# A change to a kernel

A Trainium2 kernel in raw Bass. Each change is traced through the code before it is run; then its result is given, and at the end why.

## The inputs

From the reference program:

~~~python
kernel_name = 'mk_xattn_ffn_d1_seqx_r8_0a059a'
~~~

The reference program's inputs, by name, type and shape:

~~~text
x: float32 [4, 256, 256]
ctx_1024: float32 [4, 256, 128]
L0_xattn_in_proj_w: float32 [256, 128]
L0_xattn_conv_w: float32 [256, 4]
L0_xattn_conv_b: float32 [256]
L0_xattn_x_proj_w: float32 [40, 256]
L0_xattn_dt_proj_w: float32 [256, 8]
L0_xattn_dt_proj_b: float32 [256]
L0_xattn_A_log: float32 [256, 16]
L0_xattn_D: float32 [256]
L0_ffn_Wg: float32 [256, 8]
L0_ffn_w1: float32 [8, 256, 1024]
L0_ffn_w2: float32 [8, 1024, 256]
~~~

## The kernel

This version passes the check below. Parts that the changes do not touch are left out, as marked.

~~~python
from contextlib import ExitStack
import numpy as np
import concourse.bass as bass
from concourse import mybir
F32 = mybir.dt.float32
F32R = mybir.dt.float32r
BF16 = mybir.dt.bfloat16
U32 = mybir.dt.uint32
ALU = mybir.AluOpType
ACT = mybir.ActivationFunctionType
AX = mybir.AxisListType
P = 128
B, L, DM = 4, 256, 256
DC = 128
DI, DS, TAPS, DR = 256, 16, 4, 8
EC = DI // P
T = B * L
TILES = T // P
HALVES = 2
HT = T // HALVES
HTILES = HT // P
HB = B // HALVES
NE, TOPK, DFF = 8, 2, 1024
CAP = (5 * T * TOPK // NE + 3) // 4
SLOTS = NE * CAP
ET = (CAP + P - 1) // P
EROWS = [min(P, CAP - t * P) for t in range(ET)]
FC = DFF // P
KC = DM // P
ROW = DM + 2
NROWS = T * TOPK
DROPPED = 8192.0
EPS = 1e-5
CB, DTB, DSK, ALOG, NCH = 0, 1, 2, 3, 3 + DS
CID, CTRI, CDST = 0, P, 2 * P
CIOTA = CDST + TILES * TOPK
NCONST = CIOTA + NE
BC = 2 * DS
XPC = 3 * BC + DR
WP = 4
FP = FC // WP
RING = 4
SUMS = 2
AHEAD = RING + 1
PROJ, DELTA, ZTURN, TURN, LOGIT, COUNT = 3, 5, 8, 2, 4, 9
SILU = RING + 1
def halves(hb):
    return slice(hb * HT, (hb + 1) * HT)
def build(nc, x, ctx_t, inproj_t, xproj_t, dtproj_t, conv_w, chan, wg, w1, w2, consts, sel, out):
    xe_dram = nc.dram_tensor("expert_rows", [SLOTS, ROW], F32, kind="Internal").ap()
    res_dram = nc.dram_tensor("result_rows", [NROWS, DM], F32, kind="Internal").ap()
    last_dram = nc.dram_tensor("last_rows", [T, DM], F32, kind="Internal").ap()
    with ExitStack() as ctx:
        def alloc(stack, name, shape, dt=F32):
            return stack.enter_context(nc.sbuf_tensor(name, shape, dt))
        def sb(name, shape, dt=F32):
            return alloc(ctx, name, shape, dt)
        cst = sb("cst", [P, NCONST])
# ... lines 59 to 62 left out
        w1raw = sb("w1raw", [P, KC, DFF])
        w2raw = sb("w2raw", [P, FC, DM])
        w1hi = sb("w1hi", [P, KC, DFF], F32R)
        w1lo = sb("w1lo", [P, KC, DFF], F32R)
# ... lines 67 to 92 left out
        multi = sb("multi", [P, TILES, NE], BF16)
        pos = sb("pos", [P, TILES, TOPK])
        slot = sb("slot", [P, TILES, TOPK])
        sloti = sb("sloti", [P, TILES, TOPK], U32)
        gates = sb("gates", [P, NE * ET, 1])
        dst = sb("dst", [P, NE * ET, 1], U32)
        scan_mem = ExitStack()
        def sm(name, shape, dt=F32):
            return alloc(scan_mem, name, shape, dt)
        xnat = sm("xnat", [P, TILES, DM])
        zst = sm("zst", [P, TILES, DM])
        xrow = sm("xrow", [P, TILES, TOPK, ROW])
        inps = sm("inps", [P, DI])
        cwb = sm("cwb", [P, TAPS, DI])
        ctxs = sm("ctxs", [P, T])
        xps = sm("xps", [P, EC, XPC])
        dtps = sm("dtps", [3 * BC + DR, DI])
        dtlo = sm("dtlo", [3 * BC + DR, T])
        u = sm("u", [P, EC, T])
        delta = sm("delta", [P, EC, T])
# ... lines 113 to 116 left out
        spr = [sm(f"spr{i}", [P, EC, HT]) for i in range(HALVES)]
        bsb = [sm(f"bsb{i}", [P, HT]) for i in range(RING)]
        dbu = [sm(f"dbu{i}", [P, EC, HT]) for i in range(RING)]
        da = [sm(f"da{i}", [P, EC, HT]) for i in range(RING)]
        h = [sm(f"h{i}", [P, EC, HT]) for i in range(RING)]
        hc = [sm(f"hc{i}", [P, EC, HT]) for i in range(2)]
        zs = w2raw
        spe, spl = [hc[0], w1raw[:, 0, :]], [dbu[0], w1raw[:, 1, :]]
        spe[1], spl[1] = [a.rearrange("p (c t) -> p c t", c=EC) for a in (spe[1], spl[1])]
        xnt = spr[0]
        scan_mem.close()
        w2hi = sb("w2hi", [P, FC, DM], F32R)
        w2lo = sb("w2lo", [P, FC, DM], F32R)
        xe = sb("xe", [P, ET, ROW])
        xthi = sb("xthi", [P, KC, SLOTS], F32R)
        xtlo = sb("xtlo", [P, KC, SLOTS], F32R)
        hthi = sb("hthi", [P, FC, CAP], F32R)
        htlo = sb("htlo", [P, FC, CAP], F32R)
        eot = sb("eot", [P, KC, CAP])
        eo = sb("eo", [P, ET, DM])
        resl = sb("resl", [P, TOPK, TILES, DM])
        lastl = sb("lastl", [P, TILES, DM])
        over = sb("over", [P, ET, 1])
        lastd = sb("lastd", [P, ET, 1], U32)
        ps = ctx.enter_context(nc.psum_tensor("ps", [P, 8, HT], F32))
        y = ps[:, 0:2, :].rearrange("p b (t e) -> p (b t) e", e=DI)
        WORK, CBANK, BBANK = 2, 4, 6
        PBANK, DBANK = [BBANK, WORK], [WORK, WORK + 1, WORK + 1, WORK]
        s = {n: ctx.enter_context(nc.semaphore(n)) for n in (
            "ctx_in0 ctx_in1 inp_in x_in small_in sel_in w1_in w2_in xe_in fill_made xe_filled res_filled "
            "z_stats z_rstd z_scale zs_done zt_psum zt_done wg_psum wg_done "
            "cw_in ch_in cw_done conv_psum u_done xp_psum dtlo_done hi_done stack_done "
            "dt_psum sp_abs sp_exp sp_relu sp_sum sp_ln delta_done du_done a_exp a_done "
            "b_psum first_dbu b_done c_psum da_done scan_done dbu_done mult_done ysum_done "
            "y_half y_used x1_done ln_var ln_rstd ln_scale xn_done xt_psum xt_done lg_psum lg_done top_sub top_exp "
            "multi_done pos_psum pos_done gates_done slots_done scattered "
            "w1hi_done w1lo_done w2hi_done w2lo_done xet_psum xthi_done xtlo_done meta_done "
            "h_psum hthi_done htlo_done o_psum o_done r_psum r_act r_dve res_out "
            "res_in0 res_in1 last_in0 last_in1 last_in2 last_in3 last_out last_dst part_done sum_done out_done dve_step").split()}
        block = ctx.enter_context(nc.Block())
        @block.sync
        def _(sp):
            sp.dma_start(inps[:], inproj_t).then_inc(s["inp_in"], 16)
            for hb in range(HALVES):
                sp.dma_start(ctxs[:, halves(hb)], ctx_t[:, halves(hb)]).then_inc(s[f"ctx_in{hb}"], 16)
            sp.dma_start(xnat[:], x).then_inc(s["x_in"], 16)
            sp.dma_start(cst[:], consts).then_inc(s["small_in"], 16)
            sp.dma_start(dtps[3 * BC:3 * BC + DR, :], dtproj_t).then_inc(s["small_in"], 16)
            sp.dma_start(wgs[:], wg).then_inc(s["small_in"], 16)
            sp.dma_start(sels[:], sel).then_inc(s["sel_in"], 16)
            sp.wait_ge(s["fill_made"], 1)
            sp.dma_start(xe_dram.rearrange("(t p) r -> p t r", p=P),
                         fill[:, None, :].to_broadcast([P, SLOTS // P, ROW])).then_inc(s["xe_filled"], 16)
            sp.dma_start(res_dram.rearrange("(t p) r -> p t r", p=P),
                         fill[:, None, 0:DM].to_broadcast([P, NROWS // P, DM])).then_inc(s["res_filled"], 16)
            sp.dma_start(last_dram.rearrange("(t p) r -> p t r", p=P),
                         fill[:, None, 0:DM].to_broadcast([P, TILES, DM])).then_inc(s["res_filled"], 16)
            sp.wait_ge(s["zt_psum"], TILES // 2)
            sp.dma_start(w2raw[:], w2[0]).then_inc(s["w2_in"], 16)
            sp.wait_ge(s["delta_done"], EC * HALVES)
            sp.dma_start(w1raw[:], w1[0]).then_inc(s["w1_in"], 16)
            def rows_in(e):
                sp.dma_start(xe[:, 0:2, :], xe_dram[e * CAP:e * CAP + 2 * P].rearrange("(t p) r -> p t r", p=P)).then_inc(s["xe_in"], 16)
                sp.dma_start(xe[0:EROWS[2], 2, :], xe_dram[e * CAP + 2 * P:(e + 1) * CAP]).then_inc(s["xe_in"], 16)
            sp.wait_ge(s["scattered"], 16 * TILES * TOPK)
            rows_in(0)
            for e in range(1, NE):
                sp.wait_ge(s["w1hi_done"], WP * e)
                sp.wait_ge(s["w1lo_done"], WP * e)
                sp.dma_start(w1raw[:], w1[e]).then_inc(s["w1_in"], 16)
                sp.wait_ge(s["xet_psum"], e)
                sp.wait_ge(s["meta_done"], 2 * e)
                rows_in(e)
                sp.wait_ge(s["w2hi_done"], WP * e)
                sp.wait_ge(s["w2lo_done"], WP * e)
                sp.dma_start(w2raw[:], w2[e]).then_inc(s["w2_in"], 16)
            sp.wait_ge(s["res_out"], 16 * (NE - 1) * ET)
            for q in range(2):
                for k in range(TOPK):
                    rows = res_dram[k * T + q * HT:k * T + (q + 1) * HT]
                    sp.dma_start(resl[:, k, 4 * q:4 * q + 4, :], rows.rearrange("(t p) d -> p t d", p=P)
                                 ).then_inc(s[f"res_in{q}"], 16)
            sp.wait_ge(s["last_out"], 16 * ET)
            for q in range(4):
                sp.dma_start(lastl[:, 2 * q:2 * q + 2, :],
                             last_dram[q * 2 * P:(q + 1) * 2 * P].rearrange("(t p) d -> p t d", p=P)
                             ).then_inc(s[f"last_in{q}"], 16)
            for q in range(4):
                sp.wait_ge(s["sum_done"], q + 1)
                sp.dma_start(out[q * 2 * P:(q + 1) * 2 * P].rearrange("(t p) d -> p t d", p=P),
                             x1[:, 2 * q:2 * q + 2, :]).then_inc(s["out_done"], 16)
            sp.wait_ge(s["out_done"], 64)
        @block.gpsimd
        def _(pool):
# ... lines 211 to 219 left out
            def max_plus_exp(hb):
                for c in range(EC):
                    pool.wait_ge(s["sp_relu"], hb * EC + c + 1)
                    pool.wait_ge(s["sp_exp"], hb * EC + c + 1)
                    nc.gpsimd.tensor_tensor(spr[hb][:, c, :], spr[hb][:, c, :], spe[hb][:, c, :], ALU.add
                                            ).then_inc(s["sp_sum"], 1)
            def delta_u(hb, chunks):
                for c in chunks:
                    pool.wait_ge(s["delta_done"], EC * hb + c + 1)
                    nc.gpsimd.tensor_tensor(du[:, c, halves(hb)], delta[:, c, halves(hb)],
                                            u[:, c, halves(hb)], ALU.mult).then_inc(s["du_done"], 1)
            def step(hb, g, r):
                pool.wait_ge(s["b_done"], g + 1)
                pool.wait_ge(s["scan_done"], g + 1)
                nc.gpsimd.tensor_tensor(dbu[r][:], du[:, :, halves(hb)],
                                        bsb[r][:, None, :].to_broadcast([P, EC, HT]), ALU.mult
                                        ).then_inc(s["dbu_done"], 1)
            def steps(hb, lo, hi):
                with pool.Fori(lo, hi) as i:
                    for r in range(RING):
                        step(hb, RING * i + r, r)
            def row_rstd(hb):
                tiles = slice(hb * HTILES, (hb + 1) * HTILES)
                pool.wait_ge(s["ln_var"], hb + 1)
                nc.gpsimd.tensor_tensor(rx[:, tiles], vx[:, tiles], nhalf[:, tiles], ALU.pow
                                        ).then_inc(s["ln_rstd"], 1)
            def send(hb):
                pool.wait_ge(s["gates_done"], hb + 1)
                pool.wait_ge(s["slots_done"], hb + 1)
                for j in range(hb * HTILES, (hb + 1) * HTILES):
                    pool.wait_ge(s["xn_done"], j + 1)
                    for k in range(TOPK):
                        nc.gpsimd.indirect_dma_start(
                            xe_dram, bass.IndirectOffsetOnAxis(ap=sloti[:, j, k:k + 1], axis=0),
                            xrow[:, j, k, :], None, bounds_check=SLOTS - 1, oob_is_err=False
                        ).then_inc(s["scattered"], 16)
            max_plus_exp(0)
            delta_u(0, [0])
            pool.wait_ge(s["du_done"], EC)
            for g in range(1, RING):
                step(0, g, g)
            steps(0, 1, 3)
            max_plus_exp(1)
            steps(0, 3, 4)
            delta_u(1, range(EC))
            pool.wait_ge(s["du_done"], EC * HALVES)
            steps(1, 4, 6)
            row_rstd(0)
            steps(1, 6, 8)
            pool.wait_ge(s["xe_filled"], 16)
            send(0)
            row_rstd(1)
            send(1)
            pool.wait_ge(s["res_filled"], 32)
            def send_results(e):
                last = e == NE - 1
                for t in range(ET):
                    if t < 2:
                        pool.wait_ge(s["r_act"], 2 * e + t + 1)
                    else:
                        pool.wait_ge(s["r_dve"], e + 1)
                    rows = lastd[0:EROWS[t], t, :] if last else dst[0:EROWS[t], e * ET + t, :]
                    if last and t == 0:
                        pool.wait_ge(s["last_dst"], 2)
                    nc.gpsimd.indirect_dma_start(
                        last_dram if last else res_dram, bass.IndirectOffsetOnAxis(ap=rows, axis=0),
                        eo[0:EROWS[t], t, :], None, bounds_check=(T if last else NROWS) - 1, oob_is_err=False
                    ).then_inc(s["last_out" if last else "res_out"], 16)
            for e in range(NE):
                pool.wait_ge(s["w2_in"], 16 * (e + 1))
                for m in range(WP):
                    fs = slice(m * FP, (m + 1) * FP)
                    pool.wait_ge(s["w2hi_done"], WP * e + m + 1)
                    nc.gpsimd.tensor_tensor(w2lo[:, fs, :], w2raw[:, fs, :], w2hi[:, fs, :].bitcast(F32),
                                            ALU.subtract).then_inc(s["w2lo_done"], 1)
                if e >= 1:
                    send_results(e - 1)
            send_results(NE - 1)
        @block.scalar
        def _(act):
            act.dma_start(cwb[:], conv_w[None, :, :].to_broadcast([P, TAPS, DI])).then_inc(s["cw_in"], 16)
            act.dma_start(ch[:], chan).then_inc(s["ch_in"], 16)
            act.dma_start(xps[:], xproj_t).then_inc(s["small_in"], 16)
            def conv_silu(hb):
                for c in range(EC):
                    act.wait_ge(s["conv_psum"], hb * EC + c + 1)
                    nc.scalar.activation(u[:, c, halves(hb)], ps[:, WORK + c, :], ACT.Silu,
                                         bias=ch[:, c, CB:CB + 1]).then_inc(s["u_done"], 1)
# ... lines 308 to 317 left out
            def z_silu(tiles):
                for j in tiles:
                    ins = nc.scalar.activation(zs[:, j, :], xnat[:, j, :], ACT.Silu,
                                               bias=nmz[:, j:j + 1], scale=rz[:, j:j + 1])
                ins.then_inc(s["zs_done"], 1)
# ... lines 323 to 348 left out
            def z_turned(m):
                act.wait_ge(s["zt_psum"], m + 1)
                nc.scalar.activation(zst[:, 2 * m:2 * m + 2, :],
                                     ps[:, WORK + m % 2, :].rearrange("p (j d) -> p j d", j=2), ACT.Copy
                                     ).then_inc(s["zt_done"], 1)
# ... lines 354 to 361 left out
            def b_copies(last):
                while copied[0] <= min(last, HALVES * DS - 1):
                    b_copy(copied[0])
                    copied[0] += 1
# ... lines 366 to 375 left out
            def x1_turned(hb, m):
                act.wait_ge(s["xt_psum"], 2 * hb + m + 1)
                nc.scalar.activation(xnt[:, :, m * 2 * P:(m + 1) * 2 * P],
                                     ps[:, WORK + m, :].rearrange("p (c t) -> p c t", c=KC),
                                     ACT.Copy).then_inc(s["xt_done"], 1)
            def logits_out(hb, m):
                act.wait_ge(s["lg_psum"], 2 * hb + m + 1)
                nc.scalar.activation(lg[:, hb * HTILES + 2 * m:hb * HTILES + 2 * m + 2, :],
                                     ps[:, WORK + m, 0:2 * NE].rearrange("p (t e) -> p t e", e=NE),
                                     ACT.Copy).then_inc(s["lg_done"], 1)
            def counts_out(hb):
                act.wait_ge(s["pos_psum"], hb + 1)
                nc.scalar.activation(cum[:], ps[:, WORK, 0:HTILES * NE].rearrange("p (t e) -> p t e", e=NE),
                                     ACT.Copy).then_inc(s["pos_done"], 1)
            def normalise(j):
                act.wait_ge(s["ln_scale"], j // HTILES + 1)
                nc.scalar.activation(xrow[:, j, :, 0:DM],
                                     x1[:, j:j + 1, :].to_broadcast([P, TOPK, DM]), ACT.Identity,
                                     bias=nmx[:, j:j + 1], scale=rx[:, j:j + 1]).then_inc(s["xn_done"], 1)
            def top_exp(hb):
                act.wait_ge(s["top_sub"], hb + 1)
                tiles = slice(hb * HTILES, (hb + 1) * HTILES)
                nc.scalar.activation(etop[:, tiles, :], etop[:, tiles, :], ACT.Exp).then_inc(s["top_exp"], 1)
            act.wait_ge(s["a_done"], 2)
            for g in range(HALVES * DS):
                if g == 0:
                    b_copies(0)
                decay(g)
                b_copies(g + 2)
                if g == SILU:
# ... lines 406 to 425 left out
                if n == COUNT:
                    counts_out(0)
                if LOGIT + 2 <= n < LOGIT + 2 + HTILES:
                    normalise(n - LOGIT - 2)
                if n == COUNT:
                    top_exp(0)
            z_silu(range(HTILES, TILES))
            nc.scalar.activation(warm[:], nhalf[:], ACT.Exp)
            z_turned(2)
            z_turned(3)
            x1_turned(1, 0)
            x1_turned(1, 1)
            logits_out(1, 0)
            logits_out(1, 1)
            normalise(HTILES)
            normalise(HTILES + 1)
            top_exp(1)
            counts_out(1)
            normalise(HTILES + 2)
            normalise(HTILES + 3)
            def split_w1(e, m):
                cols = slice(m * FP * P, (m + 1) * FP * P)
                act.wait_ge(s["w1_in"], 16 * (e + 1))
                act.wait_ge(s["h_psum"], FC * e)
                nc.scalar.activation(w1hi[:, :, cols], w1raw[:, :, cols], ACT.Copy
                                     ).then_inc(s["w1hi_done"], 1)
            def split_w2(e, m):
                fs = slice(m * FP, (m + 1) * FP)
                act.wait_ge(s["w2_in"], 16 * (e + 1))
                act.wait_ge(s["o_psum"], e)
                nc.scalar.activation(w2hi[:, fs, :], w2raw[:, fs, :], ACT.Copy).then_inc(s["w2hi_done"], 1)
            def rows_hi(e):
                act.wait_ge(s["xet_psum"], e + 1)
                nc.scalar.activation(xthi[:, :, bass.ds(e * CAP, CAP)], ps[:, 6:8, 0:CAP], ACT.Copy
                                     ).then_inc(s["xthi_done"], 1)
            def hidden_hi(e, f):
                act.wait_ge(s["h_psum"], e * FC + f + 1)
                nc.scalar.activation(hthi[:, f, :], ps[:, f % 4, 0:CAP], ACT.Relu).then_inc(s["hthi_done"], 1)
            def gated_rows(e):
                act.wait_ge(s["r_psum"], e + 1)
                act.wait_ge(s["res_out"], 16 * ET * e)
                for t in range(2):
                    nc.scalar.activation(eo[:, t, :], ps[:, 6, t * DM:(t + 1) * DM], ACT.Copy,
                                         scale=gates[:, bass.ds(e * ET + t, 1), 0]).then_inc(s["r_act"], 1)
            def expert(e, first, last):
                for f in range(FC):
                    hidden_hi(e, f)
                    if f < WP:
                        split_w2(e, f)
                    if f == 3 and not first:
                        gated_rows(e - 1)
                if not last:
                    rows_hi(e + 1)
                    for m in range(WP):
                        split_w1(e + 1, m)
                act.wait_ge(s["o_psum"], e + 1)
                nc.scalar.activation(eot[:], ps[:, 4:6, 0:CAP], ACT.Copy).then_inc(s["o_done"], 1)
            for m in range(WP):
                split_w1(0, m)
            rows_hi(0)
            expert(0, True, False)
            with act.Fori(1, NE - 1) as e:
                expert(e, False, False)
            expert(NE - 1, False, True)
            gated_rows(NE - 1)
        @block.tensor
        def _(pe):
# ... lines 493 to 528 left out
            def c_cast(hb, g, n, par):
                pe.wait_ge(s["mult_done"], RING + g - SUMS + 1)
                nc.tensor.matmul(ps[:, CBANK + par, :], sels[:, bass.ds((DS + n) * P, P)],
                                 stack[:, halves(hb)], start=True, stop=True).then_inc(s["c_psum"], 1)
# ... lines 533 to 590 left out
            def step(hb, n, par):
                g = hb * DS + n
                for cast, lead in ((c_cast, 1), (b_cast, AHEAD)):
                    if not isinstance(n, int) or n + lead < DS:
                        cast(hb, g + lead, n + lead, (par + lead) % SUMS)
                    elif hb + 1 < HALVES:
                        cast(hb + 1, g + lead, n + lead - DS, (par + lead) % SUMS)
                if not isinstance(n, int) or n > 0 or hb > 0:
                    if isinstance(n, int) and n == 0:
                        state_sum(g - 1, 1 - par, last=True)
                    else:
                        state_sum(g - 1, 1 - par)
# ... lines 603 to 673 left out
            def split_mm(out_, hi_a, lo_a, hi_b, lo_b, start, stop):
                nc.tensor.matmul(out_, hi_a, hi_b, start=start, stop=False)
                nc.tensor.matmul(out_, hi_a, lo_b, start=False, stop=False)
                return nc.tensor.matmul(out_, lo_a, hi_b, start=False, stop=stop)
            def turn_rows(e):
                pe.wait_ge(s["xe_in"], 32 * (e + 1))
                for c in range(KC):
                    for t in range(ET):
                        ins = nc.tensor.transpose(ps[:, 6 + c, t * P:t * P + EROWS[t]],
                                                  xe[0:EROWS[t], t, c * P:(c + 1) * P],
                                                  cst[0:EROWS[t], CID:CID + EROWS[t]])
                ins.then_inc(s["xet_psum"], 1)
            def turn_results(e):
                pe.wait_ge(s["o_done"], e + 1)
                for t in range(ET):
                    for c in range(KC):
                        ins = nc.tensor.transpose(
                            ps[0:EROWS[t], 6 + t // 2, (t % 2) * DM + c * P:(t % 2) * DM + (c + 1) * P],
                            eot[:, c, t * P:t * P + EROWS[t]], ident)
                ins.then_inc(s["r_psum"], 1)
            def expert(e, first, last):
                pe.wait_ge(s["xthi_done"], e + 1)
                pe.wait_ge(s["xtlo_done"], e + 1)
                slots = bass.ds(e * CAP, CAP)
                for f in range(FC):
                    if f % FP == 0:
                        pe.wait_ge(s["w1hi_done"], WP * e + f // FP + 1)
                        pe.wait_ge(s["w1lo_done"], WP * e + f // FP + 1)
                    if f >= 4:
                        pe.wait_ge(s["htlo_done"], e * FC + f - 3)
                    fs = slice(f * P, (f + 1) * P)
                    for c in range(KC):
                        ins = split_mm(ps[:, f % 4, 0:CAP], w1hi[:, c, fs], w1lo[:, c, fs],
                                       xthi[:, c, slots], xtlo[:, c, slots], c == 0, c == KC - 1)
                    ins.then_inc(s["h_psum"], 1)
                    if f == 1 and not first:
                        turn_results(e - 1)
                if not last:
                    if not first:
                        pe.wait_ge(s["r_act"], 2 * e)
                        pe.wait_ge(s["r_dve"], e)
                    turn_rows(e + 1)
                pe.wait_ge(s["o_done"], e)
                for f in range(FC):
                    if f % FP == 0:
                        pe.wait_ge(s["w2hi_done"], WP * e + f // FP + 1)
                        pe.wait_ge(s["w2lo_done"], WP * e + f // FP + 1)
                    pe.wait_ge(s["htlo_done"], e * FC + f + 1)
                    for c in range(KC):
                        cs = slice(c * P, (c + 1) * P)
                        ins = split_mm(ps[:, 4 + c, 0:CAP], w2hi[:, f, cs], w2lo[:, f, cs],
                                       hthi[:, f, :], htlo[:, f, :], f == 0, f == FC - 1)
                ins.then_inc(s["o_psum"], 1)
            pe.wait_ge(s["scattered"], 16 * TILES * TOPK)
            pe.wait_ge(s["w1hi_done"], WP)
            for _ in range(7):
                nc.tensor.matmul(ps[:, 4, :], w1hi[:, 0, 0:P], w1hi[:, 0, 0:HT], start=True, stop=True)
            turn_rows(0)
            expert(0, True, False)
            with pe.Fori(1, NE - 1) as e:
                expert(e, False, False)
            expert(NE - 1, False, True)
            pe.wait_ge(s["r_act"], 2 * (NE - 1))
            turn_results(NE - 1)
        @block.vector
        def _(dve):
            linked = [0]
            def link(ins):
                linked[0] += 1
                ins.then_inc(s["dve_step"], 1)
                dve.wait_ge(s["dve_step"], linked[0])
            dve.wait_ge(s["inp_in"], 16)
            dve.wait_ge(s["cw_in"], 16)
            nc.vector.tensor_tensor(cwb[:], cwb[:], inps[:, None, :].to_broadcast([P, TAPS, DI]), ALU.mult
                                    ).then_inc(s["cw_done"], 1)
            dve.sem_inc(s["mult_done"], RING)
            for r in range(RING):
                nc.vector.memset(da[r][:].rearrange("p c (b l) -> p (c b) l", l=L)[:, :, 0:1], 0.0
                                 ).then_inc(s["scan_done"], 1)
            dve.wait_ge(s["x_in"], 16)
# ... lines 754 to 758 left out
            link(ins)
            nc.vector.tensor_scalar(vz[:], mvz[:, :, 1], EPS, None, ALU.add).then_inc(s["z_stats"], 1)
            dve.wait_ge(s["z_rstd"], 1)
            nc.vector.scalar_tensor_tensor(out=nmz[:], in0=mvz[:, :, 0], scalar=-1.0, in1=rz[:],
                                           op0=ALU.mult, op1=ALU.mult).then_inc(s["z_scale"], 1)
            dve.wait_ge(s["wg_psum"], 1)
            nc.vector.scalar_tensor_tensor(
                out=wgs[:], in0=ps[:, 0:1, 0:NE].to_broadcast([P, KC, NE]), scalar=-1.0 / DM, in1=wgs[:],
                op0=ALU.mult, op1=ALU.add).then_inc(s["wg_done"], 1)
            def parts(hb):
                cols = halves(hb)
# ... lines 770 to 791 left out
                    nc.vector.tensor_tensor(d, spl[hb][:, c, :], d, ALU.add).then_inc(s["delta_done"], 1)
# ... lines 793 to 816 left out
            def mult(g, r):
                dve.wait_ge(s["scan_done"], g + RING + 1)
                dve.wait_ge(s["c_psum"], g + 1)
                dve.wait_ge(s["ysum_done"], g + 1)
                bank = CBANK + r % SUMS
                nc.vector.tensor_tensor(hc[r % SUMS][:], h[r][:],
                                        ps[:, bank:bank + 1, :].to_broadcast([P, EC, HT]),
                                        ALU.mult).then_inc(s["mult_done"], 1)
            def step(g, r):
                scan(g + 1, (r + 1) % RING)
                mult(g, r)
# ... lines 828 to 831 left out
            def gate_y(hb, m):
                tiles = slice(hb * HTILES + 2 * m, hb * HTILES + 2 * m + 2)
                return nc.vector.tensor_tensor(x1[:, tiles, :], y[:, 2 * m:2 * m + 2, :], zst[:, tiles, :],
                                               ALU.mult)
# ... lines 836 to 839 left out
            def variance(hb):
                tiles = slice(hb * HTILES, (hb + 1) * HTILES)
                dve.wait_ge(s["x1_done"], 2 * hb + 2)
                for j in range(hb * HTILES, (hb + 1) * HTILES):
                    ins = nc.vector.bn_stats(stats[:, j, :], x1[:, j, :])
                link(ins)
                for j in range(hb * HTILES, (hb + 1) * HTILES):
                    ins = nc.vector.bn_aggr(mvx[:, j, :], stats[:, j, :])
                link(ins)
                nc.vector.tensor_scalar(vx[:, tiles], mvx[:, tiles, 1], EPS, None, ALU.add
                                        ).then_inc(s["ln_var"], 1)
# ... lines 851 to 877 left out
            def place(hb):
                tiles = slice(hb * HTILES, (hb + 1) * HTILES)
                dve.wait_ge(s["top_exp"], hb + 1)
                link(nc.vector.tensor_reduce(rsum[:, tiles], etop[:, tiles, :], AX.X, ALU.add))
                link(nc.vector.reciprocal(rsum[:, tiles], rsum[:, tiles]))
                nc.vector.tensor_tensor(xrow[:, tiles, :, DM], etop[:, tiles, 0:TOPK],
                                        rsum[:, tiles, None].to_broadcast([P, HTILES, TOPK]), ALU.mult
                                        ).then_inc(s["gates_done"], 1)
                dve.wait_ge(s["pos_done"], hb + 1)
                link(nc.vector.tensor_tensor(ohc[:, tiles, :, :], oh[:, tiles, :, :],
                                             cum[:, :, None, :].to_broadcast([P, HTILES, TOPK, NE]), ALU.mult))
                link(nc.vector.tensor_reduce(pos[:, tiles, :], ohc[:, tiles, :, :], AX.X, ALU.add))
                link(nc.vector.scalar_tensor_tensor(out=slot[:, tiles, :], in0=topf[:, tiles, :],
                                                    scalar=float(CAP), in1=pos[:, tiles, :],
                                                    op0=ALU.mult, op1=ALU.add))
                link(nc.vector.tensor_scalar(pos[:, tiles, :], pos[:, tiles, :], float(CAP), DROPPED,
                                             ALU.is_ge, ALU.mult))
                nc.vector.tensor_tensor(sloti[:, tiles, :], slot[:, tiles, :], pos[:, tiles, :], ALU.add
                                        ).then_inc(s["slots_done"], 1)
            dve.wait_ge(s["delta_done"], EC)
            nc.vector.tensor_tensor(du[:, 1, halves(0)], delta[:, 1, halves(0)], u[:, 1, halves(0)],
                                    ALU.mult).then_inc(s["du_done"], 1)
            dve.wait_ge(s["du_done"], EC)
            dve.wait_ge(s["b_done"], 1)
            nc.vector.tensor_tensor(dbu[0][:], du[:, :, halves(0)],
                                    bsb[0][:, None, :].to_broadcast([P, EC, HT]), ALU.mult
# ... lines 904 to 924 left out
            choose(0)
            steps(6, 7)
            place(0)
            for r in range(RING - 1):
                step(2 * DS - RING + r, r)
            mult(2 * DS - 1, RING - 1)
            dve.wait_ge(s["zt_done"], 4)
            dve.wait_ge(s["y_half"], HALVES)
            link(gate_y(1, 0))
            add_x(1, 0)
            dve.wait_ge(s["ysum_done"], HALVES * DS + SUMS)
            link(gate_y(1, 1))
            add_x(1, 1)
            variance(1)
            choose(1)
            place(1)
            def low_w1(e, m):
                cols = slice(m * FP * P, (m + 1) * FP * P)
                dve.wait_ge(s["w1hi_done"], WP * e + m + 1)
                nc.vector.tensor_tensor(w1lo[:, :, cols], w1raw[:, :, cols], w1hi[:, :, cols].bitcast(F32),
                                        ALU.subtract).then_inc(s["w1lo_done"], 1)
            def rows_lo(e):
                slots = bass.ds(e * CAP, CAP)
                dve.wait_ge(s["xe_in"], 32 * (e + 1))
                for t0, t1, rows in ((0, 2, P), (2, 3, EROWS[2])):
                    tiles = bass.ds(e * ET + t0, t1 - t0)
                    nc.vector.tensor_copy(gates[0:rows, tiles, :], xe[0:rows, t0:t1, DM:DM + 1])
                    nc.vector.tensor_copy(dst[0:rows, tiles, :], xe[0:rows, t0:t1, DM + 1:ROW]
                                          ).then_inc(s["meta_done"], 1)
                dve.wait_ge(s["xthi_done"], e + 1)
                nc.vector.tensor_tensor(xtlo[:, :, slots], ps[:, 6:8, 0:CAP], xthi[:, :, slots].bitcast(F32),
                                        ALU.subtract).then_inc(s["xtlo_done"], 1)
            def hidden_lo(e, f):
                dve.wait_ge(s["hthi_done"], e * FC + f + 1)
                nc.vector.scalar_tensor_tensor(out=htlo[:, f, :], in0=ps[:, f % 4, 0:CAP], scalar=0.0,
                                               in1=hthi[:, f, :].bitcast(F32), op0=ALU.max,
                                               op1=ALU.subtract).then_inc(s["htlo_done"], 1)
            def gated_rows(e):
                t = ET - 1
                dve.wait_ge(s["r_psum"], e + 1)
                dve.wait_ge(s["res_out"], 16 * ET * e)
                nc.vector.tensor_scalar(eo[0:EROWS[t], t, :], ps[0:EROWS[t], 7, 0:DM],
                                        gates[0:EROWS[t], bass.ds(e * ET + t, 1), 0], None, ALU.mult
                                        ).then_inc(s["r_dve"], 1)
            def expert(e, first, last):
                for f in range(FC):
                    hidden_lo(e, f)
                    if f == 3 and not first:
                        gated_rows(e - 1)
                if not last:
                    rows_lo(e + 1)
                    for m in range(WP):
                        low_w1(e + 1, m)
            for m in range(WP):
                low_w1(0, m)
            rows_lo(0)
            expert(0, True, False)
            with dve.Fori(1, NE - 1) as e:
                expert(e, False, False)
            for t0, t1, rows in ((0, 2, P), (2, 3, EROWS[2])):
                number = xe[0:rows, t0:t1, DM + 1:ROW]
# ... lines 986 to 991 left out
            for q in range(2):
                dve.wait_ge(s[f"res_in{q}"], 16 * TOPK)
                for k in range(TOPK):
                    tiles = slice(4 * q, 4 * q + 4)
                    if k:
                        dve.wait_ge(s["part_done"], TOPK * q + k)
                    nc.vector.tensor_tensor(x1[:, tiles, :], x1[:, tiles, :], resl[:, k, tiles, :], ALU.add
                                            ).then_inc(s["part_done"], 1)
# ... lines 1000 to 1005 left out
def kernel(x, ctx_1024, L0_xattn_in_proj_w, L0_xattn_conv_w, L0_xattn_conv_b, L0_xattn_x_proj_w,
# ... lines 1007 to 1011 left out
    def by_chunk(a):
        a = np.asarray(a)
        return a.reshape(a.shape[0] // P, P, -1).transpose(1, 0, 2)
    x_proj = np.asarray(L0_xattn_x_proj_w).T
    chan = np.concatenate([np.asarray(a).reshape(DI, -1) for a in (
        L0_xattn_conv_b, L0_xattn_dt_proj_b, L0_xattn_D, L0_xattn_A_log)], axis=1)
    consts = np.zeros((P, NCONST), np.float32)
# ... lines 1019 to 1024 left out
    sel = np.zeros((3, BC, BC, P), ml_dtypes.bfloat16)
    for n in range(BC):
        sel[:, n, n, :] = 1.0
    arrays = {
# ... lines 1029 to 1033 left out
        "conv_w": np.asarray(L0_xattn_conv_w).reshape(DI, TAPS).T,
        "chan": by_chunk(chan),
        "wg": by_chunk(L0_ffn_Wg),
        "w1": np.asarray(L0_ffn_w1).reshape(NE, KC, P, DFF).transpose(0, 2, 1, 3),
        "w2": np.asarray(L0_ffn_w2).reshape(NE, FC, P, DM).transpose(0, 2, 1, 3),
        "consts": consts,
        "sel": sel.reshape(3 * BC, BC * P),
    }
    nc = bacc.Bacc("TRN2", target_bir_lowering=False, num_devices=1)
    ins, feed = {}, {}
    for name, a in arrays.items():
        a = np.ascontiguousarray(a)
        feed["in_" + name] = a
        ins[name] = nc.dram_tensor("in_" + name, a.shape, mybir.dt.from_np(a.dtype), kind="ExternalInput").ap()
    out = nc.dram_tensor("out", [T, DM], F32, kind="ExternalOutput").ap()
    build(nc, out=out, **ins)
# ... lines 1050 to 1052 left out
~~~

## The check

Each version is built for the chip and then run in the instruction-level simulator with its race detector on. The run must end, and the outputs must be finite and agree with the reference within bounds. A version can fail by a data race, a semaphore race, a deadlock, NaN or inf, wrong values, a read of memory that it has not written, or a refusal by the build. The simulator fills memory that was never written with NaN and refuses most reads of bytes that still belong to an earlier tile.

## Change 1, to the kernel above

~~~diff
--- before.py
+++ after.py
@@ -46,7 +46,8 @@
 SILU = RING + 1
 def halves(hb):
     return slice(hb * HT, (hb + 1) * HT)
-def build(nc, x, ctx_t, inproj_t, xproj_t, dtproj_t, conv_w, chan, wg, w1, w2, consts, sel, out):
+def build(nc, x, ctx_t, inproj_t, xproj_t, dtproj_t, conv_w, chan, wg, w1, w2, consts, slot_numbers, sel,
+          out):
     xe_dram = nc.dram_tensor("expert_rows", [SLOTS, ROW], F32, kind="Internal").ap()
     res_dram = nc.dram_tensor("result_rows", [NROWS, DM], F32, kind="Internal").ap()
     last_dram = nc.dram_tensor("last_rows", [T, DM], F32, kind="Internal").ap()
@@ -96,14 +97,16 @@
         sloti = sb("sloti", [P, TILES, TOPK], U32)
         gates = sb("gates", [P, NE * ET, 1])
         dst = sb("dst", [P, NE * ET, 1], U32)
+        xe = sb("xe", [P, ET, ROW])
+        meta0 = sb("meta0", [P, ET, 2])
+        numbers = sb("numbers", [P, CAP])
         scan_mem = ExitStack()
         def sm(name, shape, dt=F32):
             return alloc(scan_mem, name, shape, dt)
+        xrow = sm("xrow", [P, TILES, TOPK, ROW])
+        proj = sm("proj", [P, (1 + TAPS) * DI])
         xnat = sm("xnat", [P, TILES, DM])
         zst = sm("zst", [P, TILES, DM])
-        xrow = sm("xrow", [P, TILES, TOPK, ROW])
-        inps = sm("inps", [P, DI])
-        cwb = sm("cwb", [P, TAPS, DI])
         ctxs = sm("ctxs", [P, T])
         xps = sm("xps", [P, EC, XPC])
         dtps = sm("dtps", [3 * BC + DR, DI])
@@ -120,22 +123,24 @@
         da = [sm(f"da{i}", [P, EC, HT]) for i in range(RING)]
         h = [sm(f"h{i}", [P, EC, HT]) for i in range(RING)]
         hc = [sm(f"hc{i}", [P, EC, HT]) for i in range(2)]
+        inps = proj[:, 0:DI]
+        cwb = proj[:, DI:].rearrange("p (k d) -> p k d", d=DI)
+        takes = proj[:, 0:HTILES * CAP].rearrange("p (t n) -> p t n", n=CAP)
         zs = w2raw
         spe, spl = [hc[0], w1raw[:, 0, :]], [dbu[0], w1raw[:, 1, :]]
         spe[1], spl[1] = [a.rearrange("p (c t) -> p c t", c=EC) for a in (spe[1], spl[1])]
         xnt = spr[0]
         scan_mem.close()
+        resl = sb("resl", [P, TOPK, TILES, DM])
+        lastl = sb("lastl", [P, TILES, DM])
         w2hi = sb("w2hi", [P, FC, DM], F32R)
         w2lo = sb("w2lo", [P, FC, DM], F32R)
-        xe = sb("xe", [P, ET, ROW])
         xthi = sb("xthi", [P, KC, SLOTS], F32R)
         xtlo = sb("xtlo", [P, KC, SLOTS], F32R)
         hthi = sb("hthi", [P, FC, CAP], F32R)
         htlo = sb("htlo", [P, FC, CAP], F32R)
         eot = sb("eot", [P, KC, CAP])
         eo = sb("eo", [P, ET, DM])
-        resl = sb("resl", [P, TOPK, TILES, DM])
-        lastl = sb("lastl", [P, TILES, DM])
         over = sb("over", [P, ET, 1])
         lastd = sb("lastd", [P, ET, 1], U32)
         ps = ctx.enter_context(nc.psum_tensor("ps", [P, 8, HT], F32))
@@ -149,14 +154,14 @@
             "dt_psum sp_abs sp_exp sp_relu sp_sum sp_ln delta_done du_done a_exp a_done "
             "b_psum first_dbu b_done c_psum da_done scan_done dbu_done mult_done ysum_done "
             "y_half y_used x1_done ln_var ln_rstd ln_scale xn_done xt_psum xt_done lg_psum lg_done top_sub top_exp "
-            "multi_done pos_psum pos_done gates_done slots_done scattered "
+            "multi_done pos_psum pos_done gates_done slots_done scattered0 scattered1 takes_done numbers_in meta_in "
             "w1hi_done w1lo_done w2hi_done w2lo_done xet_psum xthi_done xtlo_done meta_done "
             "h_psum hthi_done htlo_done o_psum o_done r_psum r_act r_dve res_out "
             "res_in0 res_in1 last_in0 last_in1 last_in2 last_in3 last_out last_dst part_done sum_done out_done dve_step").split()}
         block = ctx.enter_context(nc.Block())
         @block.sync
         def _(sp):
-            sp.dma_start(inps[:], inproj_t).then_inc(s["inp_in"], 16)
+            sp.dma_start(inps, inproj_t).then_inc(s["inp_in"], 16)
             for hb in range(HALVES):
                 sp.dma_start(ctxs[:, halves(hb)], ctx_t[:, halves(hb)]).then_inc(s[f"ctx_in{hb}"], 16)
             sp.dma_start(xnat[:], x).then_inc(s["x_in"], 16)
@@ -171,21 +176,29 @@
                          fill[:, None, 0:DM].to_broadcast([P, NROWS // P, DM])).then_inc(s["res_filled"], 16)
             sp.dma_start(last_dram.rearrange("(t p) r -> p t r", p=P),
                          fill[:, None, 0:DM].to_broadcast([P, TILES, DM])).then_inc(s["res_filled"], 16)
+            sp.wait_ge(s["delta_done"], EC * HALVES)
+            sp.dma_start(w1raw[:], w1[0]).then_inc(s["w1_in"], 16)
             sp.wait_ge(s["zt_psum"], TILES // 2)
             sp.dma_start(w2raw[:], w2[0]).then_inc(s["w2_in"], 16)
-            sp.wait_ge(s["delta_done"], EC * HALVES)
-            sp.dma_start(w1raw[:], w1[0]).then_inc(s["w1_in"], 16)
             def rows_in(e):
                 sp.dma_start(xe[:, 0:2, :], xe_dram[e * CAP:e * CAP + 2 * P].rearrange("(t p) r -> p t r", p=P)).then_inc(s["xe_in"], 16)
                 sp.dma_start(xe[0:EROWS[2], 2, :], xe_dram[e * CAP + 2 * P:(e + 1) * CAP]).then_inc(s["xe_in"], 16)
-            sp.wait_ge(s["scattered"], 16 * TILES * TOPK)
+            sp.dma_start(numbers[:], slot_numbers).then_inc(s["numbers_in"], 16)
+            sp.wait_ge(s["scattered0"], 16 * HTILES * TOPK)
             rows_in(0)
             for e in range(1, NE):
                 sp.wait_ge(s["w1hi_done"], WP * e)
                 sp.wait_ge(s["w1lo_done"], WP * e)
                 sp.dma_start(w1raw[:], w1[e]).then_inc(s["w1_in"], 16)
+                if e == 1:
+                    sp.wait_ge(s["scattered1"], 16 * HTILES * TOPK)
+                    sp.dma_start(meta0[:, 0:2, :], xe_dram[0:2 * P, DM:ROW].rearrange("(t p) r -> p t r", p=P)
+                                 ).then_inc(s["meta_in"], 16)
+                    sp.dma_start(meta0[0:EROWS[2], 2, :], xe_dram[2 * P:CAP, DM:ROW]
+                                 ).then_inc(s["meta_in"], 16)
                 sp.wait_ge(s["xet_psum"], e)
-                sp.wait_ge(s["meta_done"], 2 * e)
+                if e > 1:
+                    sp.wait_ge(s["meta_done"], 2 * e)
                 rows_in(e)
                 sp.wait_ge(s["w2hi_done"], WP * e)
                 sp.wait_ge(s["w2lo_done"], WP * e)
@@ -252,7 +265,7 @@
                         nc.gpsimd.indirect_dma_start(
                             xe_dram, bass.IndirectOffsetOnAxis(ap=sloti[:, j, k:k + 1], axis=0),
                             xrow[:, j, k, :], None, bounds_check=SLOTS - 1, oob_is_err=False
-                        ).then_inc(s["scattered"], 16)
+                        ).then_inc(s[f"scattered{hb}"], 16)
             max_plus_exp(0)
             delta_u(0, [0])
             pool.wait_ge(s["du_done"], EC)
@@ -269,6 +282,7 @@
             pool.wait_ge(s["xe_filled"], 16)
             send(0)
             row_rstd(1)
+            pool.wait_ge(s["xe_in"], 32)
             send(1)
             pool.wait_ge(s["res_filled"], 32)
             def send_results(e):
@@ -297,7 +311,7 @@
             send_results(NE - 1)
         @block.scalar
         def _(act):
-            act.dma_start(cwb[:], conv_w[None, :, :].to_broadcast([P, TAPS, DI])).then_inc(s["cw_in"], 16)
+            act.dma_start(cwb, conv_w[None, :, :].to_broadcast([P, TAPS, DI])).then_inc(s["cw_in"], 16)
             act.dma_start(ch[:], chan).then_inc(s["ch_in"], 16)
             act.dma_start(xps[:], xproj_t).then_inc(s["small_in"], 16)
             def conv_silu(hb):
@@ -396,6 +410,12 @@
                 act.wait_ge(s["top_sub"], hb + 1)
                 tiles = slice(hb * HTILES, (hb + 1) * HTILES)
                 nc.scalar.activation(etop[:, tiles, :], etop[:, tiles, :], ACT.Exp).then_inc(s["top_exp"], 1)
+            def split_w1(e, m):
+                cols = slice(m * FP * P, (m + 1) * FP * P)
+                act.wait_ge(s["w1_in"], 16 * (e + 1))
+                act.wait_ge(s["h_psum"], FC * e)
+                nc.scalar.activation(w1hi[:, :, cols], w1raw[:, :, cols], ACT.Copy
+                                     ).then_inc(s["w1hi_done"], 1)
             act.wait_ge(s["a_done"], 2)
             for g in range(HALVES * DS):
                 if g == 0:
@@ -429,6 +449,8 @@
                     normalise(n - LOGIT - 2)
                 if n == COUNT:
                     top_exp(0)
+            for m in range(WP):
+                split_w1(0, m)
             z_silu(range(HTILES, TILES))
             nc.scalar.activation(warm[:], nhalf[:], ACT.Exp)
             z_turned(2)
@@ -443,12 +465,6 @@
             counts_out(1)
             normalise(HTILES + 2)
             normalise(HTILES + 3)
-            def split_w1(e, m):
-                cols = slice(m * FP * P, (m + 1) * FP * P)
-                act.wait_ge(s["w1_in"], 16 * (e + 1))
-                act.wait_ge(s["h_psum"], FC * e)
-                nc.scalar.activation(w1hi[:, :, cols], w1raw[:, :, cols], ACT.Copy
-                                     ).then_inc(s["w1hi_done"], 1)
             def split_w2(e, m):
                 fs = slice(m * FP, (m + 1) * FP)
                 act.wait_ge(s["w2_in"], 16 * (e + 1))
@@ -480,8 +496,6 @@
                         split_w1(e + 1, m)
                 act.wait_ge(s["o_psum"], e + 1)
                 nc.scalar.activation(eot[:], ps[:, 4:6, 0:CAP], ACT.Copy).then_inc(s["o_done"], 1)
-            for m in range(WP):
-                split_w1(0, m)
             rows_hi(0)
             expert(0, True, False)
             with act.Fori(1, NE - 1) as e:
@@ -708,13 +722,15 @@
                     ins.then_inc(s["h_psum"], 1)
                     if f == 1 and not first:
                         turn_results(e - 1)
-                if not last:
-                    if not first:
-                        pe.wait_ge(s["r_act"], 2 * e)
-                        pe.wait_ge(s["r_dve"], e)
+                if not last and not first:
+                    pe.wait_ge(s["r_act"], 2 * e)
+                    pe.wait_ge(s["r_dve"], e)
                     turn_rows(e + 1)
-                pe.wait_ge(s["o_done"], e)
+                if not first:
+                    pe.wait_ge(s["o_done"], e)
                 for f in range(FC):
+                    if first and f == 4:
+                        turn_rows(1)
                     if f % FP == 0:
                         pe.wait_ge(s["w2hi_done"], WP * e + f // FP + 1)
                         pe.wait_ge(s["w2lo_done"], WP * e + f // FP + 1)
@@ -724,11 +740,24 @@
                         ins = split_mm(ps[:, 4 + c, 0:CAP], w2hi[:, f, cs], w2lo[:, f, cs],
                                        hthi[:, f, :], htlo[:, f, :], f == 0, f == FC - 1)
                 ins.then_inc(s["o_psum"], 1)
-            pe.wait_ge(s["scattered"], 16 * TILES * TOPK)
             pe.wait_ge(s["w1hi_done"], WP)
-            for _ in range(7):
+            for _ in range(6):
                 nc.tensor.matmul(ps[:, 4, :], w1hi[:, 0, 0:P], w1hi[:, 0, 0:HT], start=True, stop=True)
-            turn_rows(0)
+            pe.wait_ge(s["xe_in"], 32)
+            for c in range(KC):
+                for t in range(ET):
+                    nc.tensor.matmul(ps[:, 6 + c, t * P:t * P + EROWS[t]],
+                                     xe[0:EROWS[t], t, c * P:(c + 1) * P],
+                                     cst[0:EROWS[t], CID:CID + EROWS[t]], start=(t == 0), stop=False,
+                                     skip_group_check=True)
+            for t in range(HTILES):
+                pe.wait_ge(s["takes_done"], t + 1)
+                pe.wait_ge(s["xn_done"], HTILES + t + 1)
+                for c in range(KC):
+                    ins = nc.tensor.matmul(ps[:, 6 + c, 0:CAP], xrow[:, HTILES + t, 0, c * P:(c + 1) * P],
+                                           takes[:, t, :], start=False, stop=(t == HTILES - 1),
+                                           skip_group_check=True)
+            ins.then_inc(s["xet_psum"], 1)
             expert(0, True, False)
             with pe.Fori(1, NE - 1) as e:
                 expert(e, False, False)
@@ -744,7 +773,7 @@
                 dve.wait_ge(s["dve_step"], linked[0])
             dve.wait_ge(s["inp_in"], 16)
             dve.wait_ge(s["cw_in"], 16)
-            nc.vector.tensor_tensor(cwb[:], cwb[:], inps[:, None, :].to_broadcast([P, TAPS, DI]), ALU.mult
+            nc.vector.tensor_tensor(cwb, cwb, inps[:, None, :].to_broadcast([P, TAPS, DI]), ALU.mult
                                     ).then_inc(s["cw_done"], 1)
             dve.sem_inc(s["mult_done"], RING)
             for r in range(RING):
@@ -894,6 +923,11 @@
                                              ALU.is_ge, ALU.mult))
                 nc.vector.tensor_tensor(sloti[:, tiles, :], slot[:, tiles, :], pos[:, tiles, :], ALU.add
                                         ).then_inc(s["slots_done"], 1)
+            def low_w1(e, m):
+                cols = slice(m * FP * P, (m + 1) * FP * P)
+                dve.wait_ge(s["w1hi_done"], WP * e + m + 1)
+                nc.vector.tensor_tensor(w1lo[:, :, cols], w1raw[:, :, cols], w1hi[:, :, cols].bitcast(F32),
+                                        ALU.subtract).then_inc(s["w1lo_done"], 1)
             dve.wait_ge(s["delta_done"], EC)
             nc.vector.tensor_tensor(du[:, 1, halves(0)], delta[:, 1, halves(0)], u[:, 1, halves(0)],
                                     ALU.mult).then_inc(s["du_done"], 1)
@@ -928,6 +962,8 @@
             for r in range(RING - 1):
                 step(2 * DS - RING + r, r)
             mult(2 * DS - 1, RING - 1)
+            for m in range(WP):
+                low_w1(0, m)
             dve.wait_ge(s["zt_done"], 4)
             dve.wait_ge(s["y_half"], HALVES)
             link(gate_y(1, 0))
@@ -938,19 +974,19 @@
             variance(1)
             choose(1)
             place(1)
-            def low_w1(e, m):
-                cols = slice(m * FP * P, (m + 1) * FP * P)
-                dve.wait_ge(s["w1hi_done"], WP * e + m + 1)
-                nc.vector.tensor_tensor(w1lo[:, :, cols], w1raw[:, :, cols], w1hi[:, :, cols].bitcast(F32),
-                                        ALU.subtract).then_inc(s["w1lo_done"], 1)
+            def metas(e, first):
+                if first:
+                    dve.wait_ge(s["meta_in"], 32)
+                else:
+                    dve.wait_ge(s["xe_in"], 32 * (e + 1))
+                for t0, t1, rows in ((0, 2, P), (2, 3, EROWS[2])):
+                    tiles = bass.ds(e * ET + t0, t1 - t0)
+                    two = meta0[0:rows, t0:t1, :] if first else xe[0:rows, t0:t1, DM:ROW]
+                    nc.vector.tensor_copy(gates[0:rows, tiles, :], two[:, :, 0:1])
+                    nc.vector.tensor_copy(dst[0:rows, tiles, :], two[:, :, 1:2]
+                                          ).then_inc(s["meta_done"], 1)
             def rows_lo(e):
                 slots = bass.ds(e * CAP, CAP)
-                dve.wait_ge(s["xe_in"], 32 * (e + 1))
-                for t0, t1, rows in ((0, 2, P), (2, 3, EROWS[2])):
-                    tiles = bass.ds(e * ET + t0, t1 - t0)
-                    nc.vector.tensor_copy(gates[0:rows, tiles, :], xe[0:rows, t0:t1, DM:DM + 1])
-                    nc.vector.tensor_copy(dst[0:rows, tiles, :], xe[0:rows, t0:t1, DM + 1:ROW]
-                                          ).then_inc(s["meta_done"], 1)
                 dve.wait_ge(s["xthi_done"], e + 1)
                 nc.vector.tensor_tensor(xtlo[:, :, slots], ps[:, 6:8, 0:CAP], xthi[:, :, slots].bitcast(F32),
                                         ALU.subtract).then_inc(s["xtlo_done"], 1)
@@ -971,12 +1007,25 @@
                     hidden_lo(e, f)
                     if f == 3 and not first:
                         gated_rows(e - 1)
+                if first:
+                    metas(0, True)
                 if not last:
+                    metas(e + 1, False)
                     rows_lo(e + 1)
                     for m in range(WP):
                         low_w1(e + 1, m)
-            for m in range(WP):
-                low_w1(0, m)
+            dve.wait_ge(s["slots_done"], HALVES)
+            dve.wait_ge(s["numbers_in"], 16)
+            tiles = slice(HTILES, TILES)
+            link(nc.vector.tensor_tensor(slot[:, tiles, :], slot[:, tiles, :], pos[:, tiles, :], ALU.add))
+            for t in range(HTILES):
+                ins = nc.vector.tensor_scalar(takes[:, t, :], numbers[:], slot[:, HTILES + t, 0:1], None,
+                                              ALU.is_equal)
+            link(ins)
+            for t in range(HTILES):
+                nc.vector.scalar_tensor_tensor(out=takes[:, t, :], in0=numbers[:],
+                                               scalar=slot[:, HTILES + t, 1:2], in1=takes[:, t, :],
+                                               op0=ALU.is_equal, op1=ALU.add).then_inc(s["takes_done"], 1)
             rows_lo(0)
             expert(0, True, False)
             with dve.Fori(1, NE - 1) as e:
@@ -1037,6 +1086,7 @@
         "w1": np.asarray(L0_ffn_w1).reshape(NE, KC, P, DFF).transpose(0, 2, 1, 3),
         "w2": np.asarray(L0_ffn_w2).reshape(NE, FC, P, DM).transpose(0, 2, 1, 3),
         "consts": consts,
+        "slot_numbers": np.broadcast_to(np.arange(CAP, dtype=np.float32), (P, CAP)),
         "sel": sel.reshape(3 * BC, BC * P),
     }
     nc = bacc.Bacc("TRN2", target_bir_lowering=False, num_devices=1)
~~~

### Trace

1. Hunks in order.
- `build` gains `slot_numbers`.
- `xe`, `meta0` and `numbers` become base buffers. `xrow` and `proj` lead the scan memory, with `inps`, `cwb` and `takes` as views of `proj`. `resl` and `lastl` lead the later memory.
- `scattered` splits in two; `takes_done`, `numbers_in` and `meta_in` are new.
- Sync loads w1 before w2, loads `numbers`, runs `rows_in(0)` after the first scatter half, and loads `meta0` in e=1.
- Pool waits `xe_in` 32 before `send(1)`.
- Scalar runs `split_w1(0, m)` before `z_silu(range(HTILES, TILES))`; vector runs `low_w1(0, m)` after the last `mult`.
- PE builds expert 0's rows in banks 6 and 7 by matmuls, and `turn_rows(1)` moves into the second loop at f=4.
- Vector gets `metas` and the `takes` code. The host feeds `slot_numbers`.

2. Sizes. CAP = (1280+3)//4 = 320, EROWS = 128, 128, 64, SLOTS = 2560, HTILES = 4. `takes` needs 4*320 = 1280 floats and `proj` has 5*256 = 1280, an exact fit. The base grows by 774+6+320 floats, about 4.4 KB. The total cannot be formed, since declaration lines are left out, so space stays a residual risk.

3. New overlays, in floats from the scan start. Before: `xrow` 0..4128, `proj` ..5408, `xnat` ..7456, `zst` ..9504, `ctxs` ..10528. After: `resl` 0..4096, `lastl` ..6144, `w2hi` ..8192, `w2lo` ..10240, then `xthi` to 15360 and `xtlo` to 20480. Could `w2hi` land on `zst` before `gate_y(1, ·)` reads it? `split_w2(0, 0)` follows `hidden_hi(0, 0)`, which needs `h_psum` 1. PE needs `xtlo_done` 1 for that, and vector posts it in `rows_lo(0)`, after both gate calls. `w2lo` follows `w2hi_done`. `resl` is loaded after sync has waited `scattered1` (xrow read by the scatters) and `xet_psum` 1 (xrow and takes read by PE). These overlays are ordered.

4. Does `takes` overwrite `cwb` while PE's convolution reads it? The body of `conv` is left out, but its `conv_psum` feeds `conv_silu`, then `u_done` and the scan. Vector writes `takes` only after the scan and `place(1)`. Both input DMAs were waited by `inp_in` and `cw_in` at vector's start. No overlap in time.

5. DRAM order. `rows_in(0)` waits `scattered0` at 16*4*2 = 128, which is that semaphore's full sum. The second scatter writes the same `xe_dram`; a race? Pool has `pool.wait_ge(s["xe_in"], 32)` before `send(1)`, and both loads of `rows_in(0)` are then complete. The Trainium skill's DMA page says only the full increment means landed; 32 is the full sum of two. `meta0` and `rows_in(1)` wait `scattered1` 128. Rows not yet scattered hold `fill`, written before scattering by the wait on `xe_filled`. The lines making `fill` are left out, but its first DM columns also initialise `res_dram`, whose rows are summed into the output.

6. Semaphore increments in flight. `rows_in(1)` is issued after `scattered1` (so after pool's wait for 32) and after `xet_psum` 1 (so after PE's). For e=1 the `meta_done` wait is dropped; does vector read expert 0's `xe`? `metas(0, True)` takes `meta0` instead, so PE alone reads it. At e=2 sync needs `meta_done` 4, two from `metas(0, True)` and two from `metas(1, False)`. At e=7 it needs 14, and 14 is posted by `metas(6, False)`. `w1[1]` overwrites `w1raw` after `w1hi_done` 4 and `w1lo_done` 4.

7. Deadlock around the early w1 split. Scalar waits `w1_in` 16; sync now issues that load after `delta_done` 4 alone, before waiting `zt_psum` 4, which needs the later `z_silu`. With the old order this would cycle; the swapped sync lines remove it. `low_w1(0, m)` waits `w1hi_done`, posted when scalar leaves its g loop. That loop's printed tail waits only first-half items: counts, normalise and `top_exp(0)`. Parts of `decay` and the loop are left out, and their printed call sites show no need for vector work beyond the last `mult`.

8. Deadlock around `send(1)`. Pool needs `xe_in` 32; sync needs w1 and w2 issued and `scattered0` 128, which `send(0)` supplies. PE needs `takes_done` and `xn_done` 5..8; neither needs the scatter. PE at f=4 of the second loop needs `xe_in` 64, which sync gives after `scattered1`, `meta0` and `xet_psum` 1. Scalar's `rows_hi(1)` needs `xet_psum` 2; before f=4 PE needs only `w2hi_done` 2, `w2lo_done` 2 and `htlo_done` 4, then 12-chunk counts of nothing later. Correction: `htlo_done` is at most 8 in expert 0, and 4 suffices before f=4. Scalar has posted all four w2 splits by f=3 of `hidden_hi`, and pool posts `w2lo` after `send(1)`. The chain drains.

9. PSUM bits in banks 6 and 7. For c=0: t=0 with start clears the bank's bits and writes columns 0..127. t=1 without start finds clear bits on 128..255 and overwrites; t=2 does the same on 256..319. The four `xrow` matmuls over 0:320 then find all bits set and add. The PSUM page of the Trainium skill gives exactly this rule for trn2 (add where set, overwrite where clear). Bank 7 is separate. `turn_rows(1)` later starts in banks 6 and 7 while accumulation is open in 4 and 5, so it clears nothing there; bank 6 and 7 readers of expert 0 ended by `xthi_done` 1 and `xtlo_done` 1.

10. Earlier bank readers, since the PE `scattered` wait is gone. The warm-up writes bank 4, last read by `mult(30)`. PE's second-half turn, logits and counts come first; `logits` and `counts` are partly unseen, but their inputs (x1, `multi`) come from vector after that mult. `counts_out(1)` reads bank 2; expert 0's first write there follows `xthi_done` 1, posted by scalar after `counts_out(1)`. Banks 0 and 1 are released likewise through `xtlo_done`.

11. Values of `takes`. After `place(1)`, `slot` is expert*320+position and `pos` is 0 or 8192, so their sum is the true slot. It equals one of 0..319 only for kept expert 0 rows. A first-half token cannot share a slot, because scatter slots are unique. For token tile 4+t the product xrow^T * takes puts each row in its column. Copy 0 of `xrow` serves both choices, since `normalise` broadcasts the same values to both. `link` separates the `slot` update from its uses, as the vector page's stale-scalar warning asks, and the first pass from its uses.

12. Operands. `numbers` is [128, 320] with a [128, 1] fp32 scalar, all in SBUF starting at partition 0. The matmuls have K = 128 or 64, M = 128 and N at most 320, fp32 on both sides. The gate and number copies keep [rows, n, 1] shapes. `meta0[0:64, 2]` is loaded and read on the same 64 rows. `numbers` is waited by `numbers_in` 16.

13. Weighing. No fault is met. The riskiest new access is the early read of `xe_dram` against the second scatter, closed by pool's `xe_in` 32 wait; next is the mixed accumulation in banks 6 and 7, closed by the start flag at t=0 only. Residual doubt is SBUF space and unseen lines. The forecast is that the version passes.

Verdict before the run: it passes the check (chance of passing: 85 in 100).

### Result

The version passed the check.

## Why change 1 passed

A near version deadlocked:

~~~text
DeadlockException: Deadlock detected!
simulate(): machine quiescent with 45 timeline(s) still parked — deadlock:
  core 0 I-1572: parked on SemWait { wait: SyncWait { sync_type: semaphore, id: 115, ant_name: Some("zs_done"), wait_mode: sem_ge_imm, wait_value: Some(3), wait_reg: None }, receive_overhead_ns: 29 }
  core 0 I-2584: parked on SemWait { wait: SyncWait { sync_type: semaphore, id: 171, ant_name: Some("w1hi_done"), wait_mode: sem_ge_imm, wait_value: Some(1), wait_reg: None }, receive_overhead_ns: 7 }
~~~

From that version to this one:

~~~diff
--- before.py
+++ after.py
@@ -177,8 +177,8 @@
             sp.dma_start(last_dram.rearrange("(t p) r -> p t r", p=P),
                          fill[:, None, 0:DM].to_broadcast([P, TILES, DM])).then_inc(s["res_filled"], 16)
+            sp.wait_ge(s["delta_done"], EC * HALVES)
+            sp.dma_start(w1raw[:], w1[0]).then_inc(s["w1_in"], 16)
             sp.wait_ge(s["zt_psum"], TILES // 2)
             sp.dma_start(w2raw[:], w2[0]).then_inc(s["w2_in"], 16)
-            sp.wait_ge(s["delta_done"], EC * HALVES)
-            sp.dma_start(w1raw[:], w1[0]).then_inc(s["w1_in"], 16)
             def rows_in(e):
                 sp.dma_start(xe[:, 0:2, :], xe_dram[e * CAP:e * CAP + 2 * P].rearrange("(t p) r -> p t r", p=P)).then_inc(s["xe_in"], 16)
~~~

The riskiest move is scalar's `split_w1(0, m)`, placed ahead of `z_silu(range(HTILES, TILES))`. It waits `w1_in` 16, so the w1 load must not depend on anything scalar does later. Sync runs in program order. Here it waits `delta_done` for `EC * HALVES` = 4, issues `sp.dma_start(w1raw[:], w1[0])`, and only then waits `zt_psum` for `TILES // 2` = 4.

The near version had the zt_psum wait first. Sync then held the w1 load until the fourth z turn, and the message shows I-1572 parked on `zs_done` 3, likely the tensor engine's turn of the second z half. The post it needs is the `.then_inc(s["zs_done"], 1)` of the later `z_silu`, which stands behind `split_w1(0, m)` on scalar. The ring is sync, tensor, scalar, sync. I-2584, parked on `w1hi_done` 1, is likely vector's `low_w1(0, 0)`, a victim of it. The tensor engine's code for the z turns is left out and the message names no engine, so the instruction owners are likely, not named.

The rule comes from the code: a wait that blocks a queue also blocks the load behind it. `delta_done` 4 still protects `w1raw`, whose bytes serve as `spe[1]` and `spl[1]`.

On a chip. No chip run of this version is shown, and a pass in the simulator leaves that open.

The trace in hindsight. Step 7 decided it: it named the cycle that the old sync order would close and the swapped lines that open it, which the near version's message bears out. Step 8, "12-chunk counts of nothing later", is false: FC is 8, and before f=4 the second loop has waited for `htlo_done` 4, `w2hi_done` 2 and `w2lo_done` 2. The conclusion there stands. The other recounted numbers hold: 1280 floats for `takes`, 128 per scatter half, `meta_done` 4 and 14, and `mult(30)` on bank 4. The pass settles the SBUF space doubt of step 2 and the values of `fill` in step 5 for the check. Steps 4, 5, 7 and 10 leaned partly on left-out lines.

To carry over. When work that waits for a load is moved earlier on one engine, list every wait that stands before that load on the issuing queue, and follow each to its poster: none may sit behind the moved work.
